# A change to a kernel

A Trainium2 kernel in Tile. Each change is traced through the code before it is run; then its result is given, and at the end why.

## The reference

~~~python
import numpy as np
import jax
import jax.numpy as jnp
def _softmax(x, axis=-1):
    return jax.nn.softmax(x, axis=axis)
def _gelu(x):
    return jax.nn.gelu(x, approximate=True)
def _silu(x):
    return jax.nn.silu(x)
def _sigmoid(x):
    return jax.nn.sigmoid(x)
def _layernorm(x, axis=-1, eps=1e-05):
    m = jnp.mean(x, axis=axis, keepdims=True)
    v = jnp.var(x, axis=axis, keepdims=True)
    return (x - m) / jnp.sqrt(v + eps)
def _scatter_add(tgt, idx, src, axis=0):
    return tgt.at[idx].add(src)
def _segment_sum(src, seg, n):
    return jax.ops.segment_sum(src, seg, n)
kernel_name = 'mk_pixart_seq_d1_seqx_r2_67aa4b'
def setup_inputs(seed: int=0):
    np.random.seed(seed)
    _w = jnp.asarray
    def _rec_inputs():
        import jax
        import jax.numpy as jnp
        _rk = jax.random.key(seed)
        x = -0.0003929 + 0.9999 * jax.random.normal(jax.random.fold_in(_rk, 1), (16, 1024, 512), jnp.float32)
        _lenS = 1024 - jax.random.randint(jax.random.fold_in(_rk, 7), (16,), 0, max(1, 1024 // 4) + 1, jnp.int32)
        _lenS2 = 64 - jax.random.randint(jax.random.fold_in(_rk, 8), (16,), 0, max(1, 64 // 4) + 1, jnp.int32)
        _ctx_1024P = jax.random.normal(jax.random.fold_in(_rk, 11), (16, 16, 512), jnp.float32)
        _ctx_1024c = jax.random.dirichlet(jax.random.fold_in(_rk, 511), 0.3 * jnp.ones((16,), jnp.float32), (16, 64))
        _ctx_1024t = jnp.einsum('bsk,bkd->bsd', _ctx_1024c, _ctx_1024P)
        _ctx_1024t = _ctx_1024t * jax.lax.rsqrt(jnp.mean(jnp.square(_ctx_1024t)) + 1e-12) * 0.953939
        ctx_1024 = -1.39393e-06 + 0.999914 * (_ctx_1024t + 0.3 * jax.random.normal(jax.random.fold_in(_rk, 611), (16, 64, 512), jnp.float32))
        cond_1024 = -0.00920427 + 1.00102 * jax.random.normal(jax.random.fold_in(_rk, 12), (16, 512), jnp.float32)
        return (x, ctx_1024, cond_1024)
    x, ctx_1024, cond_1024 = _rec_inputs()
    def _L0_xcond_setup():
        import jax, jax.numpy as jnp
        import numpy as np
        EPS = 1e-05
        def _ada_ln(x, c, W_ss, b_ss):
            mu = jnp.mean(x, axis=-1, keepdims=True)
            var = jnp.mean((x - mu) ** 2, axis=-1, keepdims=True)
            h = (x - mu) / jnp.sqrt(var + EPS)
            ss = jax.nn.silu(c) @ W_ss + b_ss
            scale, bias = jnp.split(ss, 2, axis=-1)
            return (1.0 + scale)[:, None, :] * h + bias[:, None, :]
        key = jax.random.key(seed)
        ks = jax.random.split(key, 12)
        B, Lq, Lkv, H = (8, 1024, 256, 512)
        s = 0.02
        return {'x_q': jax.random.normal(ks[0], (B, Lq, H), jnp.float32), 'x_kv': jax.random.normal(ks[1], (B, Lkv, H), jnp.float32), 't_vec': jax.random.normal(ks[2], (B, H), jnp.float32), 'Wq': jax.random.normal(ks[3], (H, H), jnp.float32) * s, 'bq': jnp.zeros((H,), jnp.float32), 'Wkv': jax.random.normal(ks[4], (H, 2 * H), jnp.float32) * s, 'bkv': jnp.zeros((2 * H,), jnp.float32), 'Wp': jax.random.normal(ks[5], (H, H), jnp.float32) * s, 'bp': jnp.zeros((H,), jnp.float32), 'Wss_q': jax.random.normal(ks[6], (H, 2 * H), jnp.float32) * s, 'bss_q': jnp.zeros((2 * H,), jnp.float32), 'Wss_kv': jax.random.normal(ks[7], (H, 2 * H), jnp.float32) * s, 'bss_kv': jnp.zeros((2 * H,), jnp.float32)}
    _L0_xcond_all = _L0_xcond_setup()
    _L0_xcond_in = {k: v for k, v in _L0_xcond_all.items() if k in ('Wq', 'bq', 'Wkv', 'bkv', 'Wp', 'bp', 'Wss_q', 'bss_q', 'Wss_kv', 'bss_kv')}
    del _L0_xcond_all
    return {'x': x, 'ctx_1024': ctx_1024, 'cond_1024': cond_1024, 'L0_xcond_Wq': _L0_xcond_in['Wq'], 'L0_xcond_bq': _L0_xcond_in['bq'], 'L0_xcond_Wkv': _L0_xcond_in['Wkv'], 'L0_xcond_bkv': _L0_xcond_in['bkv'], 'L0_xcond_Wp': _L0_xcond_in['Wp'], 'L0_xcond_bp': _L0_xcond_in['bp'], 'L0_xcond_Wss_q': _L0_xcond_in['Wss_q'], 'L0_xcond_bss_q': _L0_xcond_in['bss_q'], 'L0_xcond_Wss_kv': _L0_xcond_in['Wss_kv'], 'L0_xcond_bss_kv': _L0_xcond_in['bss_kv']}
def reference(x, ctx_1024, cond_1024, L0_xcond_Wq, L0_xcond_bq, L0_xcond_Wkv, L0_xcond_bkv, L0_xcond_Wp, L0_xcond_bp, L0_xcond_Wss_q, L0_xcond_bss_q, L0_xcond_Wss_kv, L0_xcond_bss_kv):
    import jax
    import jax.numpy as jnp
    def _L0_xcond_ref(x_q, x_kv, t_vec, Wq, bq, Wkv, bkv, Wp, bp, Wss_q, bss_q, Wss_kv, bss_kv):
        import jax, jax.numpy as jnp
        import numpy as np
        EPS = 1e-05
        def _ada_ln(x, c, W_ss, b_ss):
            mu = jnp.mean(x, axis=-1, keepdims=True)
            var = jnp.mean((x - mu) ** 2, axis=-1, keepdims=True)
            h = (x - mu) / jnp.sqrt(var + EPS)
            ss = jax.nn.silu(c) @ W_ss + b_ss
            scale, bias = jnp.split(ss, 2, axis=-1)
            return (1.0 + scale)[:, None, :] * h + bias[:, None, :]
        B, Lq, H = x_q.shape
        Lkv = x_kv.shape[1]
        nh = 16
        dh = H // nh
        xq = _ada_ln(x_q, t_vec, Wss_q, bss_q)
        xkv = _ada_ln(x_kv, t_vec, Wss_kv, bss_kv)
        q = (xq @ Wq + bq).reshape(B, Lq, nh, dh)
        kv = (xkv @ Wkv + bkv).reshape(B, Lkv, 2, nh, dh)
        k = kv[:, :, 0]
        v = kv[:, :, 1]
        scores = jnp.einsum('bqhd,bkhd->bhqk', q, k) / jnp.sqrt(jnp.float32(dh))
        attn = jax.nn.softmax(scores, axis=-1)
        out = jnp.einsum('bhqk,bkhd->bqhd', attn, v).reshape(B, Lq, H)
        return x_q + (out @ Wp + bp)
    x = _L0_xcond_ref(x, ctx_1024, cond_1024, L0_xcond_Wq, L0_xcond_bq, L0_xcond_Wkv, L0_xcond_bkv, L0_xcond_Wp, L0_xcond_bp, L0_xcond_Wss_q, L0_xcond_bss_q, L0_xcond_Wss_kv, L0_xcond_bss_kv)
    return x
_drawn_inputs = setup_inputs
def setup_inputs(seed=0):
    import zlib
    import numpy as np
    out = dict(_drawn_inputs(seed))
    spreads = {'L0_xcond_bq': (0.0, 2.0),
     'L0_xcond_bkv': (0.0, 0.1),
     'L0_xcond_bp': (0.0, 0.1),
     'L0_xcond_bss_q': (0.0, 0.8),
     'L0_xcond_bss_kv': (0.0, 0.341)}
    factors = {'L0_xcond_Wq': 6.191, 'L0_xcond_Wss_q': 8.0}
    for name, (base, spread) in spreads.items():
        noise = np.random.default_rng([zlib.crc32(name.encode()), seed]).standard_normal(out[name].shape)
        drawn = base * np.exp(spread * noise) if base else spread * noise
        out[name] = jnp.asarray(drawn.astype(out[name].dtype))
    for name, factor in factors.items():
        out[name] = (out[name] * factor).astype(out[name].dtype)
    return out
~~~

## The kernel

This version passes the check below. Parts that the changes do not touch are left out, as marked.

~~~python
import math
from contextlib import ExitStack
import concourse.bass as bass
import concourse.tile as tile
from concourse import mybir
from concourse._compat import with_exitstack
from concourse.masks import make_identity
F32 = mybir.dt.float32
AF = mybir.ActivationFunctionType
ALU = mybir.AluOpType
AX = mybir.AxisListType
PSUM = bass.MemoryType.PSUM
P = 128
EPS = 1e-5
@with_exitstack
def cross_attention_block(
    ctx: ExitStack,
    tc: tile.TileContext,
    x: bass.AP,
    context: bass.AP,
    cond: bass.AP,
    w_q: bass.AP,
# ... lines 23 to 32 left out
):
    nc = tc.nc
    B, LQ, H = x.shape
    LKV = context.shape[1]
    NH = 16
    DH = H // NH
    NC = H // P
    HPC = P // DH
    TB = 512
    NT = TB // P
    BPB = LQ // TB
    NB = B * BPB
    NJ = TB // 32
    HK = LKV // 2
    SCALE = 1.0 / math.sqrt(DH)
    assert H == 512 and 2 * LKV == P and BPB == 2 and NC == 4 and HPC == 4 and B == 16
    const = ctx.enter_context(tc.tile_pool(name="const", bufs=1))
    xpool = ctx.enter_context(tc.tile_pool(name="xpool", bufs=2))
    hpool = ctx.enter_context(tc.tile_pool(name="hpool", bufs=1))
    qpool = ctx.enter_context(tc.tile_pool(name="qpool", bufs=2))
    big = ctx.enter_context(tc.tile_pool(name="big", bufs=1))
    rpool = ctx.enter_context(tc.tile_pool(name="rpool", bufs=1))
    opool = ctx.enter_context(tc.tile_pool(name="opool", bufs=1))
    kvpool = ctx.enter_context(tc.tile_pool(name="kvpool", bufs=1))
    wpool = ctx.enter_context(tc.tile_pool(name="wpool", bufs=1))
    dram = ctx.enter_context(tc.tile_pool(name="dram", bufs=2, space=bass.MemoryType.DRAM))
    small = ctx.enter_context(tc.tile_pool(name="small", bufs=3))
    ps_s = ctx.enter_context(tc.tile_pool(name="ps_s", bufs=2, space=PSUM))
    ps_m = ctx.enter_context(tc.tile_pool(name="ps_m", bufs=1, space=PSUM))
    ctx.enter_context(tc.manual_schedule())
    nc.scalar.preload_act_table_set("natural_log_exp_and_others")
    ring = [0, 1, 2, 3]
    def bank(name, k=None):
        if k is None:
            k = ring.pop(0)
            ring.append(k)
        return ps_m.tile([P, TB], F32, tag=f"mm{k}", name=name)
    early = opool.tile([P, NC, TB], F32, tag="ot", name="early").rearrange("p c n -> p (c n)")
    room = [0]
    def early_tile(p, n):
        room[0] += n
        return early[:p, room[0] - n : room[0]]
    c_sb = early_tile(B, H)
    nc.sync.dma_start(c_sb, cond)
    x_tiles, r_tiles = {}, {}
    def rows_of(a, i):
        b, s = divmod(i, BPB)
        return a[b, s * TB : (s + 1) * TB, :].rearrange("(t p) h -> p t h", p=P)
    GROUPS = {"A": 0, "B": 1}
    PER = B // len(GROUPS)
    def load_x(i):
        t = xpool.tile([P, NT, H], F32, tag="x", name=f"x_{i}")
        nc.sync.dma_start(t, context_rows(i) if i in GROUPS else rows_of(x, i))
        x_tiles[i] = t
    def context_rows(i):
        b = GROUPS[i] * PER
        rows = context[b : b + PER].rearrange("b k h -> (b k) h")
        return rows.rearrange("(t p) h -> p t h", p=P)
    def load_first(k):
        if k == 0:
            x_tiles["A"] = xpool.tile([P, NT, H], F32, tag="x", name="x_A")
        nc.sync.dma_start(x_tiles["A"][:, k, :], context_rows("A")[:, k, :])
    def load_residual(i):
        tag = "r" if i < NB - 1 else "x"
        r = xpool.tile([P, NT, H], F32, tag=tag, name=f"r_{i}")
        nc.sync.dma_start(r, rows_of(x, i))
        r_tiles[i] = r
    w_ss = {}
    SS_HOMES = {
# ... lines 102 to 106 left out
    def load_scale_shift(name, w, j):
        pool, tag = SS_HOMES[name, j]
        t = pool.tile([P, NC, H], F32, tag=tag, name=f"wss_{name}_{j}")
# ... lines 110 to 124 left out
    NBR = 6 * NC
    brow = [early_tile(2 * NC, P), early_tile(NBR - 2 * NC, P)]
    BIASES = (((b_ss_kv, 2 * NC),), ((b_ss_q, 2 * NC), (b_q, NC), (b_kv[0:H], NC)))
    def load_biases(k):
        at = 0
        for src, n in BIASES[k]:
            nc.sync.dma_start(brow[k][at : at + n, :], src.rearrange("(r f) -> r f", f=P))
            at += n
    w_k_sb = big.tile([P, NC, H], F32, tag="big3", name="w_k_sb")
    wv_sums = xpool.tile([P, 4, NC // 2, H // 2], F32, tag="r", name="wv_sums")
    w_v_sb = xpool.tile([P, NC, H], F32, tag="r", name="w_v_sb")
    def load_context_weights(j, m):
        t = (w_k_sb, w_v_sb)[j]
        half = H // 2
        at = j * H + m * half
        nc.sync.dma_start(
            t[:, :, m * half : (m + 1) * half],
            w_kv[:, at : at + half].rearrange("(c p) o -> p c o", p=P),
        )
    w_q_sb = const.tile([P, NC, H], F32, name="w_q_sb")
    def load_query_weights():
        nc.sync.dma_start(w_q_sb, w_q.rearrange("(c p) o -> p c o", p=P))
    b_v_sb = opool.tile([P, H], F32, tag="s1", name="b_v_sb")
    def load_value_bias():
        b = b_kv[H : 2 * H].rearrange("(o h) -> o h", o=1)
        nc.sync.dma_start(b_v_sb, b.to_broadcast([P, H]))
    b_p_sb = const.tile([P, H], F32, name="b_p_sb")
    w_p_sb = const.tile([P, NC, H], F32, name="w_p_sb")
    def load_projection_bias():
        nc.sync.dma_start(b_p_sb, b_p.rearrange("(o h) -> o h", o=1).to_broadcast([P, H]))
    def load_projection():
        nc.sync.dma_start(w_p_sb, w_p.rearrange("(c p) o -> p c o", p=P))
# ... lines 157 to 159 left out
    ident = const.tile([P, P], F32, name="ident")
    make_identity(nc, ident)
    eps_sb = const.tile([P, 1], F32, name="eps_sb")
    nc.vector.memset(eps_sb, EPS)
    ln_half = const.tile([P, 1], F32, name="ln_half")
    nc.vector.memset(ln_half, -math.log(2.0))
    BW = 32
    WARM = 34
# ... lines 168 to 180 left out
    bias_t = const.tile([P, NBR], F32, name="bias_t")
    bq_t = bias_t[:, 4 * NC : 5 * NC]
    bk_t = bias_t[:, 5 * NC : 6 * NC]
    def biases(k):
        n = (2 * NC, 4 * NC)[k]
        pb = bank("pb", 1)
        nc.tensor.transpose(pb[:, :n], brow[k], ident[:n, :n])
        if k == 0:
            nc.vector.tensor_copy(bias_t[:, 2 * NC : 4 * NC], pb[:, :n])
        else:
            nc.vector.tensor_copy(bias_t[:, : 2 * NC], pb[:, : 2 * NC])
            nc.vector.tensor_copy(bias_t[:, 4 * NC :], pb[:, 2 * NC : n])
        at = 2 * NC if k == 0 else 0
        nc.vector.tensor_scalar_add(bias_t[:, at : at + NC], bias_t[:, at : at + NC], 1.0)
    ss, pss_tiles = {}, {}
    spares = {}
    def spare(name, half):
        if half == 0:
            spares[name] = ps_s.tile([P, 2, TB], F32, tag="s", name=name)
        return spares[name][:, half, :]
# ... lines 201 to 215 left out
    def scale_shift_taken(name, h, n=1):
        ssr[name, h] = early_tile(P, n * P)
        nc.vector.tensor_copy(ssr[name, h], pss_tiles[name][0][:, h * P : (h + n) * P])
    def scale_shift(name, off, h, n=1):
        rows = ssr.pop((name, h))
        pst = pss_tiles[name][1]
        if h == 0:
            ss[name] = const.tile([P, 2 * NC, BW], F32, name=f"ss_{name}")
# ... lines 224 to 237 left out
    def row_stats(mv, r):
        bs = small.tile([P, 6], F32, tag="bs", name="bs")
        nc.vector.bn_stats(bs, r)
        nc.vector.bn_aggr(mv, bs)
    def rstd_of(mv, n, apart):
        rstd = small.tile([P, 2, NT], F32, tag="rstdq", name="rstdq")[:, :, :n]
        work = small.tile([P, 4, NT], F32, tag="workq", name="workq")[:, :, :n]
# ... lines 245 to 264 left out
    def q_stats(i, ts=range(NT)):
        if ts[0] == 0:
            q_mv[i] = small.tile([P, NT, 2], F32, tag="mvq", name=f"mvq_{i}")
        for t in ts:
            row_stats(q_mv[i][:, t, :], x_tiles[i][:, t, :])
    def q_scale(i):
        q_rstd[i] = rstd_of(q_mv.pop(i), NT, True)
    def first_scale(h):
        q_rstd["A", h] = rstd_of(q_mv["A"][:, 2 * h : 2 * h + 2, :], 2, False)
    def normalise(dst, src, rstd, j):
        nc.scalar.activation(
            dst, src, AF.Identity, bias=rstd[:, 1, j : j + 1], scale=rstd[:, 0, j : j + 1]
        )
    def hidden(i, ts):
        for t in ts:
            row = x_tiles[i][:, t, :]
            rstd, k = (q_rstd["A", t // 2], t % 2) if i == "A" else (q_rstd[i], t)
            if i == "A" and t % 2 == 0:
                nc.vector.tensor_scalar(
                    row, row, rstd[:, 0, k : k + 1], rstd[:, 1, k : k + 1], ALU.mult, ALU.add
                )
            else:
                normalise(row, row, rstd, k)
    def residual(i, ts=range(NT)):
        for t in ts:
            nc.gpsimd.tensor_add(r_tiles[i][:, t, :], r_tiles[i][:, t, :], b_p_sb)
    k_tiles, v_tiles = {}, {}
    xt_tiles, qt_tiles, ht_tiles = {}, {}, {}
    def turn(i, ts):
        if ts[0] == 0:
            ht_tiles[i] = hpool.tile([P, 4, NC, NT, 32], F32, tag="ht", name=f"ht_{i}")
        for t in ts:
            nc.vector.transpose(
                ht_tiles[i][:, :, :, t, :].rearrange("p k c b -> p c k b"),
                x_tiles[i][:, t, :].rearrange("p (c k b) -> p c k b", c=NC, k=4),
            )
        if ts[-1] == NT - 1:
            x_tiles.pop(i)
    def features_tile(i):
        if i in GROUPS:
            pool, tag = (big, "big0") if i == "A" else (qpool, "vb")
            t = pool.tile([P, NC, TB], F32, tag=tag, name=f"xk_{i}", bufs=1)
        else:
            t = qpool.tile([P, 4, NC, NT * 32], F32, tag="xt", name=f"xt_{i}")
        xt_tiles[i] = t
        return t
    def move(i, two=False):
        ht = ht_tiles.pop(i)
        xt = features_tile(i)
        for k in range(4):
            for g in range(4):
                (nc.gpsimd if two and g % 2 else nc.sync).dma_start(
                    xt[32 * k : 32 * k + 32, g],
                    ht[32 * g : 32 * g + 32, k].rearrange("p c t b -> p c (t b)"),
                )
    def turned_features(i, t):
        if t == 0:
            features_tile(i)
        if t < 2:
            spares[i, t] = ps_s.tile([P, 2, TB], F32, tag="s", name=f"pxk_{i}_{t}")
        turned[i, t] = spares[i, t % 2][:, t // 2, :]
        for c in range(NC):
            nc.tensor.transpose(
                turned[i, t][:, c * P : (c + 1) * P], x_tiles[i][:, t, c * P : (c + 1) * P], ident
            )
# ... lines 330 to 345 left out
    def turned_products():
        features_tile(0)
        pxt.extend(spare(f"pxt_{c // 2}", c % 2) for c in range(NC))
        for t in range(NT):
            for c in range(NC):
                nc.tensor.transpose(
                    pxt[c][:, t * P : (t + 1) * P], x_tiles[0][:, t, c * P : (c + 1) * P], ident
                )
        x_tiles.pop(0)
    def turned_scaled(c):
        nc.scalar.activation(
            xt_tiles[0][:, :, c].rearrange("p g (t b) -> p t g b", t=NT),
            pxt[c].rearrange("p (t g b) -> p t g b", t=NT, g=4),
            AF.Identity,
            scale=ss["q"][:, c, 0:1],
            bias=ss["q"][:, NC + c, 0:1],
        )
    def scale_features(i, cs=range(NC)):
        xt, b = xt_tiles[i], i // BPB
        for c in cs:
            nc.scalar.activation(
                xt[:, :, c, :],
                xt[:, :, c, :],
                AF.Identity,
                scale=ss["q"][:, c, b : b + 1],
                bias=ss["q"][:, NC + c, b : b + 1],
            )
    HO, HT, HC = H // 2, TB // 2, NC // 2
    wsums, xsums = {}, {}
    def column_half(w, m, k):
        return w[:, k * HC : (k + 1) * HC, m * HO : (m + 1) * HO]
    def column_sums(name, w, tile_, steps=range(4), eng=nc.gpsimd):
        t = wsums[name] = tile_
        for k in steps:
            a, b, op = (
                (column_half(w, 1, 0), column_half(w, 1, 1), ALU.add),
                (t[:, 0], column_half(w, 0, 0), ALU.subtract),
                (column_half(w, 0, 0), column_half(w, 1, 0), ALU.subtract),
                (column_half(w, 0, 1), t[:, 1], ALU.subtract),
            )[k]
            eng.tensor_tensor(t[:, k], a, b, op)
    def feature_half(i, k, n):
        if i in GROUPS:
            return xt_tiles[i][:, k * HC : (k + 1) * HC, n * HT : (n + 1) * HT]
        return xt_tiles[i][:, 2 * n : 2 * n + 2, k * HC : (k + 1) * HC, :]
    def feature_sums(i, eng=nc.gpsimd, steps=range(4)):
        if i in GROUPS:
            if i not in xsums:
                pool, tag = (big, "big1") if i == "A" else (opool, "ot")
                xsums[i] = pool.tile([P, 4, HC, HT], F32, tag=tag, name=f"xk_sums_{i}")
        else:
            if "q" not in xsums:
                xsums["q"] = qpool.tile([P, 4, 2, HC, P], F32, tag="wq", name="xt_sums")
            xsums[i] = xsums["q"]
        t = xsums[i]
        b12 = feature_half(i, 0, 1)
        for k in steps:
            dst, a, b = (
                (t[:, 0], feature_half(i, 1, 1), b12),
                (b12, b12, feature_half(i, 0, 0)),
                (t[:, 1], feature_half(i, 1, 1), b12),
                (t[:, 2], feature_half(i, 1, 0), t[:, 1]),
            )[k]
            eng.tensor_tensor(dst, a, b, ALU.subtract)
    CONTEXT_BANKS = {
# ... lines 411 to 416 left out
    def operands(i, name, n):
        w, ws, t = {"q": w_q_sb, "k": w_k_sb, "v": w_v_sb}[name], wsums.get(name), xsums.get(i)
        return {
            1: lambda: (column_half(w, 0, 0), feature_half(i, 0, 0)),
            2: lambda: (column_half(w, 0, 1), feature_half(i, 1, 0)),
            3: lambda: (ws[:, 3], feature_half(i, 1, 1)),
            4: lambda: (column_half(w, 1, 1), t[:, 2]),
            5: lambda: (ws[:, 0], feature_half(i, 0, 1)),
            6: lambda: (ws[:, 1], t[:, 1]),
            7: lambda: (ws[:, 2], t[:, 0]),
        }[n]()
# ... lines 428 to 452 left out
    def seed(i, name, banks):
        qa[name, 1] = bank(f"p{name}_{i}_2", banks[1])
        nc.scalar.copy(qa[name, 1], qa[name, 0])
    OUTS = {1: (0, 0, 0), 2: (1, 0, 0), 6: (0, 1, 0), 7: (1, 1, 1), 3: (0, 0, 1)}
    ADDS = {2: (1, 0, 0), 5: (0, 1, 1), 4: (1, 1, 0)}
    def query_product(i, n):
        seven(i, "q", n, (0, 1))
    def query_seed(i):
        seed(i, "q", (0, 1))
    def places(dst, name, h, k, o):
        pq = qa[name, k][:, o % 2 * HT : (o % 2 + 1) * HT]
        dst = dst[:, o, :].rearrange("p (t g b) -> p g t b", t=NT, g=4)
        return (
            pq.rearrange("p (g t b) -> p g t b", g=2, t=NT),
            dst[:, 2 * h : 2 * h + 2],
        )
    def query_out(i, n):
        k, m, h = OUTS[n]
        if n == 2:
            qt_tiles[i] = qpool.tile([P, NC, TB], F32, tag="qt", name=f"qt_{i}", bufs=1)
        for o in (2 * m, 2 * m + 1):
            src, dst = places(qt_tiles[i], "q", h, k, o)
            nc.scalar.activation(dst, src, AF.Identity, bias=bq_t[:, o : o + 1])
    def query_added(i, n):
        k, m, h = ADDS[n]
        for o in (2, 3):
            src, dst = places(qt_tiles[i], "q", h, k, o)
            nc.vector.tensor_tensor(dst, src, dst, ALU.add)
    K_all = {g: kvpool.tile([P, NC, TB], F32, tag=f"K{g}", name=f"K_{g}") for g in GROUPS}
    V_all = {g: kvpool.tile([P, PER, 2, P], F32, tag=f"V{g}", name=f"V_{g}") for g in GROUPS}
    for g, at in GROUPS.items():
# ... lines 484 to 486 left out
    def key_out(i, n):
        k, m, h = OUTS[n]
        for o in (2 * m, 2 * m + 1):
            src = qa["k", k][:, o % 2 * HT : (o % 2 + 1) * HT]
            dst = K_all[i][:, o, h * HT : (h + 1) * HT]
            nc.scalar.activation(dst, src, AF.Identity, bias=bk_t[:, o : o + 1])
    def key_added(i, n):
        k, m, h = ADDS[n]
        src = qa["k", k].rearrange("p (o n) -> p o n", o=2)
        dst = K_all[i][:, 2 * m : 2 * m + 2, h * HT : (h + 1) * HT]
        nc.vector.tensor_tensor(dst, src, dst, ALU.add)
    stages = {}
    def value_places(i, m, h, k):
        if i not in stages:
            stages[i] = wpool.tile([P, NT, H], F32, tag="WT", name=f"stage_{i}")
        dst = stages[i][:, 2 * h : 2 * h + 2, m * HO : (m + 1) * HO]
        return qa["v", k].rearrange("p (t f) -> p t f", t=2), dst
    def value_out(i, n):
        k, m, h = OUTS[n]
        src, dst = value_places(i, m, h, k)
        b = b_v_sb[:, m * HO : (m + 1) * HO]
        nc.vector.tensor_tensor(dst, src, b.unsqueeze(1).to_broadcast([P, 2, HO]), ALU.add)
    def value_added(i, n):
        k, m, h = ADDS[n]
        src, dst = value_places(i, m, h, k)
        nc.vector.tensor_tensor(dst, src, dst, ALU.add)
    def value_move(i, m):
        for c in (2 * m, 2 * m + 1):
            for j in range(2):
                for z in range(2):
                    at = j * LKV + z * HK
                    nc.sync.dma_start(
                        V_all[i][32 * c : 32 * c + 32, j::2, z, :],
                        stages[i][at : at + HK, :, c * P : (c + 1) * P],
                    )
    def context_product(i, name, n):
        seven(i, name, n, CONTEXT_BANKS[i, name])
    def context_out(i, name, n):
        if i != "A" and n == 1:
            seed(i, name, CONTEXT_BANKS[i, name])
        elif n in OUTS and (i, n) != ("A", 2):
            (key_out if name == "k" else value_out)(i, n)
        else:
            (key_added if name == "k" else value_added)(i, n)
    s_tiles, m_tiles = {}, {}
    s_banks = {}
    def score_products(i, z):
        kt, qt = k_tiles[i // BPB], qt_tiles[i]
        pss = [ps_s.tile([P, 2, TB], F32, tag="s", name=f"ps_{i}_{z}_{e}") for e in range(2)]
# ... lines 536 to 545 left out
        if z == 0:
            m_tiles[i] = small.tile([P, 2, HPC, NJ], F32, tag="m2", name=f"m2_{i}")
# ... lines 548 to 551 left out
        s_tiles[i, z] = pool.tile([P, HPC, TB], F32, tag=tag, name=f"s_{i}_{z}")
        s_banks[i, z] = pss
    def maximum(i, z, e):
        nc.vector.tensor_reduce(
            m_tiles[i][:, z, 2 * e : 2 * e + 2, :],
            s_banks[i, z][e].rearrange("p r (j a) -> p r j a", a=32),
            AX.X,
            ALU.max,
            apply_transpose=True,
        )
    def copied(i, z, e):
        nc.scalar.copy(s_tiles[i, z][:, 2 * e : 2 * e + 2, :], s_banks[i, z][e])
    def scores(i, z, crossed=False):
        score_products(i, z)
        maximum(i, z, 0)
        copied(i, z, 1 if crossed else 0)
        maximum(i, z, 1)
        copied(i, z, 0 if crossed else 1)
    def both(dst, src, op):
        nc.vector.tensor_reduce(dst, src.rearrange("p z r j -> p (r j) z"), AX.X, op)
    def spread(i, src, name, other=False):
        if other:
            t = qpool.tile([P, 4, NC, NT * 32], F32, tag="xt", name=name)
            t = t.rearrange("p g c n -> p (g c n)")
        else:
            t = rpool.tile([P, HPC * TB], F32, tag="spread", name=name)
        nc.vector.transpose(t, src.unsqueeze(2).to_broadcast([P, HPC * NJ, 32]))
        return t.rearrange("p (r q) -> p r q", r=HPC)
    mb_tiles = {}
    def maxima(i):
        m = small.tile([P, HPC * NJ], F32, tag="m", name=f"m_{i}")
        both(m, m_tiles.pop(i), ALU.max)
        mb_tiles[i] = spread(i, m, f"mb_{i}", other=i == NB - 1)
    def subtract(i, eng=nc.gpsimd, zs=(0, 1)):
        for z in zs:
            eng.tensor_tensor(s_tiles[i, z], s_tiles[i, z], mb_tiles[i], ALU.subtract)
    l_tiles = {}
    def weights(i, z):
        p = s_tiles[i, z]
        nc.scalar.activation(p, p, AF.Exp, scale=SCALE)
    def sums(i, z):
        if z == 0:
            l_tiles[i] = small.tile([P, 2, HPC, NJ], F32, tag="l2", name=f"l2_{i}", bufs=1)
        nc.vector.tensor_reduce(
            l_tiles[i][:, z],
            s_tiles[i, z].rearrange("p r (j a) -> p r j a", a=32),
            AX.X,
            ALU.add,
            apply_transpose=True,
        )
    vb_tiles = {}
    def inverse(i):
        v = small.tile([P, HPC * NJ], F32, tag="v", name=f"v_{i}")
        both(v, l_tiles.pop(i), ALU.add)
        nc.vector.reciprocal(v, v)
        vb_tiles[i] = spread(i, v, f"vb_{i}", other=i == NB - 1)
    def divide(i, eng=nc.gpsimd):
        vb = vb_tiles.pop(i)
        for z in range(2):
            eng.tensor_tensor(s_tiles[i, z], s_tiles[i, z], vb, ALU.mult)
    sum_tiles, lt_tiles, vt_rows = {}, {}, {}
    def total(i):
        pool, tag = (xpool, "x") if i == NB - 2 else (big, f"big{(i + 1) % 2 * 2}")
        t = pool.tile([P, HPC, TB], F32, tag=tag, name=f"sum_{i}")
        nc.gpsimd.tensor_tensor(t, s_tiles[i, 0], s_tiles[i, 1], ALU.add)
        sum_tiles[i] = t
    def row_total(i):
        lt_tiles[i] = small.tile([P, HPC, NJ], F32, tag="lt", name=f"lt_{i}")
        nc.vector.tensor_reduce(
            lt_tiles[i],
            sum_tiles.pop(i).rearrange("p r (j a) -> p r j a", a=32),
            AX.X,
            ALU.add,
            apply_transpose=True,
        )
    def halves_total(i):
        lt_tiles[i] = small.tile([P, HPC, NJ], F32, tag="lt", name=f"lt_{i}")
        both(lt_tiles[i].rearrange("p r j -> p (r j)"), l_tiles.pop(i), ALU.add)
    def inverse_rows(i):
        lt = lt_tiles.pop(i)
        nc.vector.reciprocal(lt, lt)
        v = small.tile([P, NC, NJ], F32, tag="vr", name=f"vr_{i}")
        d = dram.tile([NC, 32, HPC, NJ], F32, tag="lt", name=f"ltd_{i}")
        nc.sync.dma_start(d.rearrange("c a r j -> (c a) r j"), lt)
        for r in range(HPC):
            nc.sync.dma_start(v[32 * r : 32 * r + 32], d[:, :, r, :].rearrange("c a j -> a c j"))
        vt_rows[i] = v
    def spread_rows(i):
        v = vt_rows.pop(i).rearrange("p c j -> p (c j)")
        t = qpool.tile([P, NC, TB], F32, tag="vb", name=f"vb_{i}", bufs=1)
        nc.vector.transpose(
            t.rearrange("p c q -> p (c q)"), v.unsqueeze(2).to_broadcast([P, NC * NJ, 32])
        )
        vb_tiles[i] = t
    def divided(i):
        vb = vb_tiles.pop(i)
        pool, tag = (big, "big2") if i == NB - 2 else (opool, "ot")
        ot = pool.tile([P, NC, TB], F32, tag=tag, name=f"ot_{i}")
        ot_tiles[i] = ot
        po = po_tiles.pop(i)
        for e in range(len(po)):
            if len(po) == NC:
                nc.vector.tensor_tensor(ot[:, e, :], po[e], vb[:, e, :], ALU.mult)
                if e < 2:
                    biased(i + 1, 2 + e)
            else:
                cs = slice(2 * e, 2 * e + 2)
                nc.vector.tensor_tensor(ot[:, cs, :], po[e], vb[:, cs, :], ALU.mult)
    po_tiles, ot_tiles = {}, {}
    def mix(i, apart=True, ks=(None,) * NC):
        vt = v_tiles[i // BPB]
        if apart:
            pairs = [ps_s.tile([P, 2, TB], F32, tag="s", name=f"po_{i}_{e}") for e in range(2)]
            po = [pairs[c // 2][:, c % 2, :] for c in range(NC)]
            po_tiles[i] = pairs
        else:
            po = [bank(f"po_{i}_{c}", ks[c]) for c in range(NC)]
            po_tiles[i] = po
        for z in range(2):
            p = s_tiles.pop((i, z))
            for c in range(NC):
                rows = slice(32 * c, 32 * c + 32)
                for r in range(HPC):
                    nc.tensor.matmul(
                        po[c][32 * r : 32 * r + 32, :],
                        lhsT=vt[rows, z, 32 * r : 32 * r + 32],
                        rhs=p[rows, r, :],
                        start=(z == 0),
                        stop=(z == 1),
                    )
    def mixed(i, es=(0, 1)):
        if es[0] == 0:
            if i == NB - 2:
                ot = hpool.tile([P, 4, NC, NT, 32], F32, tag="ht", name=f"ot_{i}")
                ot_tiles[i] = ot.rearrange("p k c t b -> p k (c t b)")
            else:
                ot_tiles[i] = opool.tile([P, NC, TB], F32, tag="ot", name=f"ot_{i}")
        n = NC // len(po_tiles[i])
        for e in es:
            for c in range(2 * e, 2 * e + 2, n):
                dst = ot_tiles[i][:, c : c + n, :] if n > 1 else ot_tiles[i][:, c, :]
                nc.scalar.copy(dst, po_tiles[i][c // n])
    pp_tiles = {}
    def project(i, t, later=False):
        pp = bank(f"pp_{i}_{t}")
        for c in range(NC):
            nc.tensor.matmul(
                pp,
                lhsT=ot_tiles[i][:, c, t * P : (t + 1) * P],
                rhs=w_p_sb[:, c, :],
                start=(c == 0),
                stop=(c == NC - 1),
            )
        pp_tiles[i, t] = pp
        if not later:
            projected(i, t)
    def projected(i, t):
        r = r_tiles[i]
        nc.vector.tensor_add(r[:, t, :], pp_tiles.pop((i, t)), r[:, t, :])
        nc.sync.dma_start(rows_of(out, i)[:, t, :], r[:, t, :])
        if t == NT - 1:
            r_tiles.pop(i)
    wt = {}
    def half_weights(k, o):
        return w_p_sb[:, k * HC : (k + 1) * HC, o * HO : (o + 1) * HO]
    def weight_sums(k):
        tt = nc.gpsimd.tensor_tensor
        if k == 0:
            wt[0] = wpool.tile([P, 4, HC, HO], F32, tag="WT", name="WT")
        WT = wt[0]
        if k == 0:
            tt(WT[:, 0], half_weights(0, 1), half_weights(1, 1), ALU.add)
        elif k == 1:
            tt(WT[:, 1], WT[:, 0], half_weights(0, 0), ALU.subtract)
        elif k == 2:
            tt(WT[:, 2], half_weights(0, 0), half_weights(0, 1), ALU.subtract)
        else:
            tt(WT[:, 3], half_weights(1, 0), WT[:, 1], ALU.subtract)
    b_first, b_second = b_p_sb[:, :HO], b_p_sb[:, HO:]
    b_diff = const.tile([P, HO], F32, name="b_diff")
    acc = {}
    def acc_bank(i, n):
        if n == 2 and i >= NB - 2:
            return 1 if i == NB - 2 else 3
        return (2 if n in (1, 6, 5, 3) else 3) - (2 if i == NB - 1 else 0)
    def biased(i, k):
        b = b_first if k == 2 else b_diff
        k = acc_bank(i, 1 if k == 2 else 7)
        acc[k] = bank(f"pp_{i}_{k}", k)
        b = b.unsqueeze(1).to_broadcast([P, 2, HO])
        nc.scalar.copy(acc[k].rearrange("p (t h) -> p t h", t=2), b)
    s1_tiles, s2_tiles, s4_tiles = {}, {}, {}
    def half_rows(i, m, k):
        return ot_tiles[i][:, k * HC : (k + 1) * HC, m * HT : (m + 1) * HT]
    def row_sums(i, n):
        tt = nc.gpsimd.tensor_tensor
        if n == 0:
            s1_tiles[i] = opool.tile([P, HC, HT], F32, tag="s1", name=f"s1_{i}")
            tt(s1_tiles[i], half_rows(i, 1, 0), half_rows(i, 0, 0), ALU.subtract)
            tt(half_rows(i, 1, 0), half_rows(i, 1, 1), half_rows(i, 1, 0), ALU.subtract)
        else:
            s2_tiles[i] = opool.tile([P, HC, HT], F32, tag="s2", name=f"s2_{i}")
            tt(s2_tiles[i], half_rows(i, 1, 1), s1_tiles[i], ALU.subtract)
            s4 = half_rows(i, 0, 1)
            if i == NB - 1:
                s4 = rpool.tile([P, HPC * TB], F32, tag="spread", name="s4")
                s4 = s4[:, : HC * HT].rearrange("p (c n) -> p c n", c=HC)
            s4_tiles[i] = s4
            tt(s4, half_rows(i, 0, 1), s2_tiles[i], ALU.subtract)
    def product(i, n):
        rows, cols = {
            1: (lambda: half_rows(i, 0, 0), lambda: half_weights(0, 0)),
            2: (lambda: half_rows(i, 0, 1), lambda: half_weights(1, 0)),
            3: (lambda: half_rows(i, 1, 1), lambda: wt[0][:, 3]),
            4: (lambda: s4_tiles.pop(i), lambda: half_weights(1, 1)),
            5: (lambda: s1_tiles.pop(i), lambda: wt[0][:, 0]),
            6: (lambda: s2_tiles.pop(i), lambda: wt[0][:, 1]),
            7: (lambda: half_rows(i, 1, 0), lambda: wt[0][:, 2]),
        }[n]
        rows, cols = rows(), cols()
        k = acc_bank(i, n)
        if n == 2:
            acc[k] = bank(f"pp_{i}_{n}", k)
        for t in range(2):
            for c in range(HC):
                nc.tensor.matmul(
                    acc[k][:, t * HO : (t + 1) * HO],
                    lhsT=rows[:, c, t * P : (t + 1) * P],
                    rhs=cols[:, c, :],
                    start=n == 2 and t == 0 and c == 0,
                    stop=c == HC - 1,
                    skip_group_check=True,
                )
    def added(i, n):
        m, o = {1: (0, 0), 2: (0, 0), 6: (0, 1), 7: (1, 1), 5: (1, 1), 4: (0, 1), 3: (1, 0)}[n]
        r = r_tiles[i][:, 2 * m : 2 * m + 2, o * HO : (o + 1) * HO]
        k = acc_bank(i, n)
        a = acc[k].rearrange("p (t h) -> p t h", t=2)
        if i == NB - 1:
            for ts in ((0,), (1,)) if n == 3 else ((0, 1),):
                ts = slice(ts[0], ts[-1] + 1)
                nc.vector.tensor_add(r[:, ts, :], a[:, ts, :], r[:, ts, :])
                if n in (2, 3, 4, 5):
                    dst = rows_of(out, i)[:, 2 * m : 2 * m + 2, o * HO : (o + 1) * HO]
                    nc.sync.dma_start(dst[:, ts, :], r[:, ts, :])
            return
        nc.vector.tensor_add(r, a, r)
        if n in (3, 4):
            nc.sync.dma_start(
                rows_of(out, i)[:, 2 * m : 2 * m + 2, :], r_tiles[i][:, 2 * m : 2 * m + 2, :]
            )
    w_k_sums = big.tile([P, 4, HC, HO], F32, tag="big2", name="w_k_sums")
    w_q_sums = qpool.tile([P, 4, HC, HO], F32, tag="wq", name="w_q_sums")
    warm = bank("warm", 1)
    for _ in range(WARM):
        nc.tensor.transpose(warm[:, :P], ident, ident)
    idle = bank("idle", 0)
    def keep_busy(n):
        for _ in range(n):
            nc.tensor.transpose(idle[:, :P], ident, ident)
# ... lines 812 to 1043 left out
    subtract(0, zs=(0,))
# ... lines 1045 to 1062 left out
    subtract(0, zs=(1,))
# ... lines 1064 to 1108 left out
    context_product("B", "v", 4)
    mix(0)
    q_stats(5, (0,))
    turn(4, (0,))
# ... lines 1113 to 1115 left out
    context_out("B", "v", 3)
    subtract(1, zs=(1,))
    subtract(1, zs=(0,))
    spread_rows(0)
    scale_features(3, (0,))
    query_seed(2)
    query_product(2, 2)
    query_product(2, 6)
    biased(0, 2)
    context_out("B", "v", 4)
    hidden(4, (3,))
# ... lines 1127 to 1196 left out
    q_stats(6, (3,))
    subtract(2, zs=(0,))
    query_product(3, 6)
    subtract(2, zs=(1,))
    added(0, 5)
    product(0, 3)
# ... lines 1203 to 1205 left out
    spread_rows(1)
# ... lines 1207 to 1213 left out
    query_product(3, 7)
    divided(1)
    query_product(3, 5)
    q_stats(6, (1,))
# ... lines 1218 to 1249 left out
    for i in range(3, NB - 2):
# ... lines 1251 to 1260 left out
        maxima(i)
        subtract(i)
        product(b, 4)
        if i < NB - 3:
            hidden(i + 3, (0, 1, 2))
        query_product(n, 2)
        query_out(n, 2)
        product(b, 3)
        spread_rows(a)
        if i < NB - 3:
            hidden(i + 3, (3,))
        added(b, 4)
        added(b, 3)
        biased(a, 2)
        load_residual(i)
        mix(a)
        divided(a)
        row_sums(a, 0)
        query_product(n, 6)
        weights(i, 0)
# ... lines 1281 to 1316 left out
        inverse_rows(i)
        if i + 3 < NB:
            move(i + 3)
        if i + 4 < NB:
            q_scale(i + 4)
    y, z = NB - 2, NB - 1
    ring[:] = [1, 0]
    scores(y, 0, crossed=True)
    query_product(z, 1)
    query_seed(z)
# ... lines 1327 to 1338 left out
    query_out(z, 7)
    subtract(y)
    product(y - 2, 4)
    query_product(z, 4)
    query_added(z, 5)
    added(y - 2, 5)
    spread_rows(y - 1)
    query_added(z, 4)
    weights(y, 0)
    added(y - 2, 4)
    query_product(z, 3)
    product(y - 2, 3)
    added(y - 2, 3)
    query_out(z, 3)
    weights(y, 1)
    scores(z, 0, crossed=True)
    total(y)
    mix(y - 1, apart=False, ks=(2, 3, 1, 0))
    residual(y - 1)
    divided(y - 1)
    scores(z, 1)
    row_total(y)
    project(y - 1, 0)
    inverse_rows(y)
    maxima(z)
    project(y - 1, 1)
    project(y - 1, 2, later=True)
    subtract(z)
    load_residual(y)
    spread_rows(y)
    projected(y - 1, 2)
    weights(z, 0)
    mix(y)
    weights(z, 1)
    project(y - 1, 3, later=True)
    divided(y)
    row_sums(y, 0)
    product(y, 1)
    sums(z, 0)
    product(y, 2)
    added(y, 1)
    sums(z, 1)
    halves_total(z)
    mix(z)
    inverse_rows(z)
    projected(y - 1, 3)
    row_sums(y, 1)
    product(y, 6)
    added(y, 2)
# ... lines 1388 to 1390 left out
    added(y, 7)
    biased(z, 2)
    product(y, 4)
    added(y, 5)
    product(y, 3)
    spread_rows(z)
    divided(z)
    row_sums(z, 0)
    product(z, 1)
    biased(z, 3)
    added(y, 3)
    added(y, 4)
    row_sums(z, 1)
    product(z, 2)
    added(z, 1)
# ... lines 1406 to 1416 left out
_INS = [
# ... lines 1418 to 1431 left out
_OUTS = [((16, 1024, 512), "float32")]
def kernel(**inputs):
# ... lines 1434 to 1440 left out
    for name in _INS:
        a = _np.ascontiguousarray(inputs[name])
        arrays[f"in_{name}_dram"] = a
        args.append(nc.dram_tensor(f"in_{name}_dram", a.shape, _mybir.dt.from_np(a.dtype), kind="ExternalInput").ap())
    for i, (shape, dtype) in enumerate(_OUTS):
        dt = _mybir.dt.from_np(_np.dtype(dtype))
        args.append(nc.dram_tensor(f"out_{i}_dram", shape, dt, kind="ExternalOutput").ap())
# ... lines 1448 to 1452 left out
~~~

## The check

Each version is built for the chip and then run in the instruction-level simulator with its race detector on. The run must end, and the outputs must be finite and agree with the reference within bounds. A version can fail by a data race, a semaphore race, a deadlock, NaN or inf, wrong values, a read of memory that it has not written, or a refusal by the build. The simulator fills memory that was never written with NaN and refuses most reads of bytes that still belong to an earlier tile. Tile gives a tile its slot at its first write; tiles of one tag take their slots in the order in which the code first writes them, while other ready work may be reordered; a deadlock over slots is found when the kernel is built. The race detector takes semaphore waits and drains, with what follows from them, as order. Queue order serves between TensorE's matmuls and transposes, except in the row-tile case below; on another engine it does not order a compute instruction's write after an earlier compute instruction's read, whatever the distance. It also counts as data races, when nothing orders them, two engines on one PSUM bank and 32-partition quadrant, reads included; two matmuls from different row tiles of one tiling mode into one bank and quadrant; and two Pool instructions in which different Q7 cores both read or both write the same 16 partitions, the cores being counted from each operand's start partition. A wait on an engine's compute instruction covers its earlier compute instructions. Most reads of SBUF or PSUM bytes last written under another tensor's name are refused, padding included.

## Change 1, to the kernel above

~~~diff
--- before.py
+++ after.py
@@ -285,9 +285,6 @@
                 )
             else:
                 normalise(row, row, rstd, k)
-    def residual(i, ts=range(NT)):
-        for t in ts:
-            nc.gpsimd.tensor_add(r_tiles[i][:, t, :], r_tiles[i][:, t, :], b_p_sb)
     k_tiles, v_tiles = {}, {}
     xt_tiles, qt_tiles, ht_tiles = {}, {}, {}
     def turn(i, ts):
@@ -590,7 +587,7 @@
         p = s_tiles[i, z]
         nc.scalar.activation(p, p, AF.Exp, scale=SCALE)
     def sums(i, z):
-        if z == 0:
+        if i not in l_tiles:
             l_tiles[i] = small.tile([P, 2, HPC, NJ], F32, tag="l2", name=f"l2_{i}", bufs=1)
         nc.vector.tensor_reduce(
             l_tiles[i][:, z],
@@ -643,20 +640,17 @@
             t.rearrange("p c q -> p (c q)"), v.unsqueeze(2).to_broadcast([P, NC * NJ, 32])
         )
         vb_tiles[i] = t
-    def divided(i):
-        vb = vb_tiles.pop(i)
-        pool, tag = (big, "big2") if i == NB - 2 else (opool, "ot")
-        ot = pool.tile([P, NC, TB], F32, tag=tag, name=f"ot_{i}")
-        ot_tiles[i] = ot
-        po = po_tiles.pop(i)
-        for e in range(len(po)):
-            if len(po) == NC:
-                nc.vector.tensor_tensor(ot[:, e, :], po[e], vb[:, e, :], ALU.mult)
-                if e < 2:
-                    biased(i + 1, 2 + e)
-            else:
-                cs = slice(2 * e, 2 * e + 2)
-                nc.vector.tensor_tensor(ot[:, cs, :], po[e], vb[:, cs, :], ALU.mult)
+    def divided(i, es=range(NC)):
+        if i not in ot_tiles:
+            pool, tag = (big, "big2") if i == NB - 2 else (opool, "ot")
+            ot_tiles[i] = pool.tile([P, NC, TB], F32, tag=tag, name=f"ot_{i}")
+        ot, po, vb = ot_tiles[i], po_tiles[i], vb_tiles[i]
+        n = NC // len(po)
+        for e in es:
+            if e < len(po):
+                cs = slice(n * e, n * e + n)
+                dst, by = (ot[:, cs, :], vb[:, cs, :]) if n > 1 else (ot[:, e, :], vb[:, e, :])
+                nc.vector.tensor_tensor(dst, po[e], by, ALU.mult)
     po_tiles, ot_tiles = {}, {}
     def mix(i, apart=True, ks=(None,) * NC):
         vt = v_tiles[i // BPB]
@@ -679,38 +673,6 @@
                         start=(z == 0),
                         stop=(z == 1),
                     )
-    def mixed(i, es=(0, 1)):
-        if es[0] == 0:
-            if i == NB - 2:
-                ot = hpool.tile([P, 4, NC, NT, 32], F32, tag="ht", name=f"ot_{i}")
-                ot_tiles[i] = ot.rearrange("p k c t b -> p k (c t b)")
-            else:
-                ot_tiles[i] = opool.tile([P, NC, TB], F32, tag="ot", name=f"ot_{i}")
-        n = NC // len(po_tiles[i])
-        for e in es:
-            for c in range(2 * e, 2 * e + 2, n):
-                dst = ot_tiles[i][:, c : c + n, :] if n > 1 else ot_tiles[i][:, c, :]
-                nc.scalar.copy(dst, po_tiles[i][c // n])
-    pp_tiles = {}
-    def project(i, t, later=False):
-        pp = bank(f"pp_{i}_{t}")
-        for c in range(NC):
-            nc.tensor.matmul(
-                pp,
-                lhsT=ot_tiles[i][:, c, t * P : (t + 1) * P],
-                rhs=w_p_sb[:, c, :],
-                start=(c == 0),
-                stop=(c == NC - 1),
-            )
-        pp_tiles[i, t] = pp
-        if not later:
-            projected(i, t)
-    def projected(i, t):
-        r = r_tiles[i]
-        nc.vector.tensor_add(r[:, t, :], pp_tiles.pop((i, t)), r[:, t, :])
-        nc.sync.dma_start(rows_of(out, i)[:, t, :], r[:, t, :])
-        if t == NT - 1:
-            r_tiles.pop(i)
     wt = {}
     def half_weights(k, o):
         return w_p_sb[:, k * HC : (k + 1) * HC, o * HO : (o + 1) * HO]
@@ -731,15 +693,19 @@
     b_diff = const.tile([P, HO], F32, name="b_diff")
     acc = {}
     def acc_bank(i, n):
+        if i == NB - 3:
+            return 1 if n in (1, 6, 5, 3) else 0
         if n == 2 and i >= NB - 2:
             return 1 if i == NB - 2 else 3
         return (2 if n in (1, 6, 5, 3) else 3) - (2 if i == NB - 1 else 0)
+    def products_of(i, n):
+        return i, (n if n == 2 else 1 if n in (1, 6, 5, 3) else 7)
     def biased(i, k):
         b = b_first if k == 2 else b_diff
-        k = acc_bank(i, 1 if k == 2 else 7)
-        acc[k] = bank(f"pp_{i}_{k}", k)
+        n = 1 if k == 2 else 7
+        t = acc[products_of(i, n)] = bank(f"pp_{i}_{n}", acc_bank(i, n))
         b = b.unsqueeze(1).to_broadcast([P, 2, HO])
-        nc.scalar.copy(acc[k].rearrange("p (t h) -> p t h", t=2), b)
+        nc.scalar.copy(t.rearrange("p (t h) -> p t h", t=2), b)
     s1_tiles, s2_tiles, s4_tiles = {}, {}, {}
     def half_rows(i, m, k):
         return ot_tiles[i][:, k * HC : (k + 1) * HC, m * HT : (m + 1) * HT]
@@ -769,13 +735,12 @@
             7: (lambda: half_rows(i, 1, 0), lambda: wt[0][:, 2]),
         }[n]
         rows, cols = rows(), cols()
-        k = acc_bank(i, n)
         if n == 2:
-            acc[k] = bank(f"pp_{i}_{n}", k)
+            acc[products_of(i, n)] = bank(f"pp_{i}_{n}", acc_bank(i, n))
         for t in range(2):
             for c in range(HC):
                 nc.tensor.matmul(
-                    acc[k][:, t * HO : (t + 1) * HO],
+                    acc[products_of(i, n)][:, t * HO : (t + 1) * HO],
                     lhsT=rows[:, c, t * P : (t + 1) * P],
                     rhs=cols[:, c, :],
                     start=n == 2 and t == 0 and c == 0,
@@ -785,8 +750,7 @@
     def added(i, n):
         m, o = {1: (0, 0), 2: (0, 0), 6: (0, 1), 7: (1, 1), 5: (1, 1), 4: (0, 1), 3: (1, 0)}[n]
         r = r_tiles[i][:, 2 * m : 2 * m + 2, o * HO : (o + 1) * HO]
-        k = acc_bank(i, n)
-        a = acc[k].rearrange("p (t h) -> p t h", t=2)
+        a = acc[products_of(i, n)].rearrange("p (t h) -> p t h", t=2)
         if i == NB - 1:
             for ts in ((0,), (1,)) if n == 3 else ((0, 1),):
                 ts = slice(ts[0], ts[-1] + 1)
@@ -1320,7 +1284,7 @@
         if i + 4 < NB:
             q_scale(i + 4)
     y, z = NB - 2, NB - 1
-    ring[:] = [1, 0]
+    w = y - 1
     scores(y, 0, crossed=True)
     query_product(z, 1)
     query_seed(z)
@@ -1342,7 +1306,7 @@
     query_product(z, 4)
     query_added(z, 5)
     added(y - 2, 5)
-    spread_rows(y - 1)
+    spread_rows(w)
     query_added(z, 4)
     weights(y, 0)
     added(y - 2, 4)
@@ -1353,35 +1317,52 @@
     weights(y, 1)
     scores(z, 0, crossed=True)
     total(y)
-    mix(y - 1, apart=False, ks=(2, 3, 1, 0))
-    residual(y - 1)
-    divided(y - 1)
+    mix(w, apart=False, ks=(1, 0, 2, 3))
+    divided(w, (0,))
+    biased(w, 2)
+    divided(w, (1,))
+    divided(w, (2,))
+    divided(w, (3,))
+    row_sums(w, 0)
+    biased(y, 2)
     scores(z, 1)
     row_total(y)
-    project(y - 1, 0)
+    product(w, 1)
+    product(w, 2)
     inverse_rows(y)
     maxima(z)
-    project(y - 1, 1)
-    project(y - 1, 2, later=True)
-    subtract(z)
+    row_sums(w, 1)
+    added(w, 1)
+    subtract(z, nc.vector, (1,))
+    subtract(z, nc.gpsimd, (0,))
+    added(w, 2)
+    biased(w, 3)
+    product(w, 6)
+    added(w, 6)
+    product(w, 7)
+    added(w, 7)
+    product(w, 5)
     load_residual(y)
     spread_rows(y)
-    projected(y - 1, 2)
+    weights(z, 1)
+    mix(y)
+    product(w, 4)
     weights(z, 0)
-    mix(y)
-    weights(z, 1)
-    project(y - 1, 3, later=True)
     divided(y)
+    biased(y, 3)
+    product(w, 3)
+    added(w, 5)
     row_sums(y, 0)
+    added(w, 4)
     product(y, 1)
+    sums(z, 1)
+    product(y, 2)
+    added(w, 3)
     sums(z, 0)
-    product(y, 2)
     added(y, 1)
-    sums(z, 1)
     halves_total(z)
     mix(z)
     inverse_rows(z)
-    projected(y - 1, 3)
     row_sums(y, 1)
     product(y, 6)
     added(y, 2)
~~~

### Trace

**Step 1, the diff in order.**
- `residual` (Pool adds of `b_p_sb`), `mixed`, `project` and `projected` go.
- `sums` makes `l_tiles[i]` on the first call for either z.
- `divided` takes `es`, stops popping, and no longer calls `biased`.
- `acc_bank` gets a case for NB-3: bank 1 for n in (1, 6, 5, 3), else bank 0.
- `acc` is keyed by `products_of(i, n)`, used in `biased`, `product` and `added`.
- Tail: `w = y - 1`. `mix(w)` uses banks (1, 0, 2, 3), and block w goes through seven products instead of `project`. `subtract(z)` is split over Vector and Pool, `weights(z, 1)` and `sums(z, 1)` come first, and `biased(y, 2)` and `biased(y, 3)` become explicit.

**Step 2, numbers.** B = 16 and BPB = 2, so NB = 32, y = 30, z = 31 and w = 29 = NB-3. `acc_bank(28, ·)` is still 2 or 3. Block w gets 1 or 0. Block y has n = 2 in bank 1, n in (1, 6, 5, 3) in bank 2, the rest in bank 3. Block z has n = 2 in bank 3, otherwise 0 or 1. The visible loop ends at i = 29, and its call `biased(a, 2)` has no `divided` behind it that relied on the removed branch: `mix(a)` leaves two pairs, not four tiles.

**Step 3, new keys.** n = 2 has key (i, 2), n in (1, 6, 5, 3) has (i, 1), and 7 and 4 have (i, 7). `biased(i, 2)` makes (i, 1), `biased(i, 3)` makes (i, 7), and `product(i, 2)` makes (i, 2). Each key in the printed tail is made before use. Closed.

**Step 4, `divided`.** With two pairs, n = 2 and es = 0..3: e = 0 and 1 write columns 0:2 and 2:4, while 2 and 3 fail `e < len(po)`. With four tiles, n = 1 and each e writes one column block. All four run for w. Every read of `ot_29` has its writer.

**Step 5, banks around `mix(w)`.** Banks 0 and 1 were last read by `query_out(z, 3)` and `query_added(z, 4)`, banks 2 and 3 by `added(y - 2, 3)` and `added(y - 2, 4)`, all earlier. `divided(w, (0,))` frees bank 1 for `biased(w, 2)`. `divided(w, (1,))` frees bank 0, taken by `product(w, 2)`. `added(w, 2)` precedes `biased(w, 3)` on bank 0. `divided(w, (2,))` precedes `biased(y, 2)` on bank 2, and bank 3 is free for `biased(y, 3)`.

**Step 6, does a product add onto the ScalarE seed?** The Trainium skill (PSUM) says ScalarE writes leave the written bits alone, and a matmul without the first flag adds where the bit is set. In bank 1, `mix(w)` wrote 512 columns in all four quadrants, so its bits are set. In bank 0, `pp_29_2` clears once at t = 0, c = 0, then writes columns 0:256 and 256:512, setting all of them. Bank 3 was also filled by `mix(w)`. Seeds are kept.

**Step 7, can bank 1 deadlock?** `product(y, 2)` first writes `pp_30_2` in bank 1, while `pp_29_1` is still to be read by `added(w, 3)`, written later in the code. PE would wait for Vector there. Ahead of that read Vector has `sums(z, 1)`, `added(w, 4)` and similar work. These need `weights(z, 1)` and w's products, all issued on PE before `product(y, 2)`. The first Vector instruction needing `product(y, 2)` is `added(y, 2)`, afterwards. There is no cycle between the queues. How the builder treats such an inversion under `manual_schedule` is not shown, so a small doubt remains.

**Step 8, SBUF tiles.** `s1_29` is read by `product(w, 5)` before `row_sums(y, 0)` rewrites the tag. `s2_29` is read by `product(w, 6)` before `row_sums(y, 1)`. s4 for w lies in place in `half_rows(w, 0, 1)`, so `product(w, 2)` must come before `row_sums(w, 1)`; it does. `r_30` takes the slot of `r_28` (tag "r", bufs 2), whose adds are done. `spread_rows(y)` takes "vb" after the last `divided(w, ...)`. The Vector `subtract(z, ..., (1,))` has two SBUF operands starting at partition 0, and precedes `weights(z, 1)`. `l_tiles[31]` is made by `sums(z, 1)`, and both halves are filled before `halves_total(z)`.

**Step 9, the algebra.** Write A_mk for `half_rows` and W_ko for `half_weights`. `row_sums` gives s1 = A10 - A00, then A10 is replaced by A11 - A10, s2 = A11 - s1, s4 = A01 - s2. `weight_sums` gives WT0 = W01 + W11, WT1 = WT0 - W00, WT2 = W00 - W01, WT3 = W10 - WT1.
- Output (0,0) is P1 + P2.
- P1 + P6 + P5 equals A11(W01 + W11 - W00) + A10·W00.
- Adding P7 = (A11 - A10)(W00 - W01) gives A11·W11 + A10·W01, the correct output (1,1).
- Adding P3 = A11·WT3 instead gives A10·W00 + A11·W10, the correct output (1,0).

So bank 1 must be read by `added(·, 1)`, `added(·, 6)`, `added(·, 5)` and `added(·, 3)`, each after its own product and before the next.

**Step 10, the order for w in bank 1.**
- `product(w, 1)`, `added(w, 1)`, `product(w, 6)`, `added(w, 6)`: sound.
- `product(w, 5)`, then much later `product(w, 3)`, and only then `added(w, 5)`.

Could key or bank separate P3 from P5? `products_of(29, 5)` and `products_of(29, 3)` are both (29, 1), one tile in bank 1, and `product` writes both n into the same columns with `start` false. The dependency tracked for `added(w, 5)` is on the latest write before it, P3's. It therefore reads b_first + P1 + P6 + P5 + P3 and adds that to output (1,1). The printed order for other blocks is `added(0, 5)` then `product(0, 3)`, `added(y - 2, 5)` before `product(y - 2, 3)`, and `added(y, 5)` before `product(y, 3)`.

**Step 11, the effect.** In block 29, rows 256:512 and columns 256:512 carry an extra A11·WT3. WT3 combines four weight blocks and the sum runs over 256 features, so the error is not rounding-sized: a sizeable fraction of the projection's own contribution. The value is finite. Bank 0 is in order: P7, `added(w, 7)`, P4, `added(w, 4)`. The stores after `added(w, 4)` and `added(w, 3)` see completed row halves.

**Step 12, weighing.** The premature P3 is certain on every schedule, since program order fixes it. The bank 1 inversion of step 7 is only a doubt about the build. The localised error could escape only under very loose bounds. The forecast is finite, wrong values in one quarter of block 29.

Verdict before the run: it gives wrong values (chance of passing: 5 in 100).

### Result

The version gave wrong values.

~~~text
output 0 (16, 1024, 512): relative error 2.451e-02 (under 2e-2 is asked for); farthest at (14, 781, 511): -2.6802420616149902 for -1.2515140771865845
~~~

## Trying a fix

Step 10 found this fault: `added(w, 5)` stands after `product(w, 3)`. The message's farthest point (14, 781, 511) is batch 14, block 29, block row 269, column 511, inside the quarter that step 11 names; relative error 2.451e-02 exceeds 2e-2. A repair must read bank 1 before P3 enters.

~~~diff
--- before.py
+++ after.py
@@ -1351,6 +1351,6 @@
     divided(y)
     biased(y, 3)
+    added(w, 5)
     product(w, 3)
-    added(w, 5)
     row_sums(y, 0)
     added(w, 4)
~~~

`added(w, 5)` now reads b_first + P1 + P6 + P5, and P3 enters bank 1 only after that read. The new wait of TensorE on Vector is safe: Vector first needs `mix(y)` and `product(w, 5)`, both issued before `product(w, 3)`. Tile count and space are unchanged, and `product(y, 2)` still waits for `added(w, 3)` as in the version that ran. A second fault hidden by the wrong quarter is possible but none shows in the printed orders. Chance of passing: 93 in 100.

The patched version passed the check.

The run confirms that reading bank 1 before P3 enters it brings the outputs within bounds; the patched version was not run on a chip. The patch cures the fault and keeps the seven products. It gives up the freedom of `product(w, 3)` to run before Vector reaches `added(w, 5)`. Placing `added(w, 5)` directly after `product(w, 5)` would be another place to mend, untested.

## Why change 1 failed

The deciding rule comes from the code: a running sum must be taken before the next product is added to it. A chip would be harmed too, since a matmul without the first flag adds where the written bit is set (the Trainium skill, PSUM). Before the change block 29 went through `project`, where each row tile had its own accumulation group, so no read could catch a later product.

The trace in hindsight. Step 10 decided it, with the real cause; step 9 gave the algebra.
Step 7, "These need `weights(z, 1)` and w's products, all issued on PE": `weights` is `nc.scalar.activation`, on ScalarE; of the two, only the products are on PE.
Step 12, "could escape only under very loose bounds": the error was 2.451e-02 against 2e-2, so a relative bound of 2.5e-2, hardly a very loose one, would have been met.
The doubt over bank 1 in step 7 is settled for the build and the simulator: the failing version and the patched version both have `product(y, 2)` before `added(w, 3)`, and both were built and ran to their outputs. No chip run shows it.

To carry over. When a block is moved to seven products sharing running sums, list for each running sum, that is for each tile in `acc`, every `product` and `added` in issue order, and check that each `added` stands after its own product and before the next one into that sum. A product into another tile of the same bank, as `product(y, 2)` before `added(w, 3)`, may stand in between if it comes after the last product into the earlier tile and nothing up to that tile's last `added` needs it or any instruction behind it on PE: its first write waits for the last use of the earlier tile.
